# A change to a kernel

A Trainium2 kernel in raw Bass. Each change is traced through the code before it is run; then its result is given, and at the end why.

## The inputs

From the reference program:

~~~python
kernel_name = 'mk_rec_standalone_d1_rec_r8_9e02f9'
_drawn_inputs = setup_inputs
def setup_inputs(seed: int=0):
    np.random.seed(seed)
    _w = jnp.asarray
    def _rec_inputs():
        import jax
        import jax.numpy as jnp
        _rk = jax.random.key(seed)
        r_input_data = jax.random.uniform(jax.random.fold_in(_rk, 1), (512, 12500), jnp.float32, 0.0, 1)
        return r_input_data
    r_input_data = _rec_inputs()
    def _L0_rec_setup():
        import jax, jax.numpy as jnp
        import numpy as np
        B, N_DIMS, EMBED_DIM = (1024, 12500, 16)
        H1, H2 = (128, 64)
        def _xavier(key, shape):
            fan_in, fan_out = (shape[-1], shape[-2] if len(shape) > 1 else shape[-1])
            lim = jnp.sqrt(6.0 / (fan_in + fan_out)).astype(jnp.float32)
            return jax.random.uniform(key, shape, jnp.float32, -lim, lim)
        key = jax.random.key(seed)
        ks = jax.random.split(key, 9)
        input_data = jax.random.uniform(ks[0], (B, N_DIMS), jnp.float32)
        W_lin = _xavier(ks[1], (1, N_DIMS))
        b_lin = jnp.zeros((1,), jnp.float32)
        factors = _xavier(ks[2], (N_DIMS, EMBED_DIM))
        W1 = _xavier(ks[3], (H1, EMBED_DIM))
        b1 = jnp.zeros((H1,), jnp.float32)
        W2 = _xavier(ks[4], (H2, H1))
        b2 = jnp.zeros((H2,), jnp.float32)
        W3 = _xavier(ks[5], (1, H2))
        b3 = jnp.zeros((1,), jnp.float32)
        return {'input_data': input_data, 'W_lin': W_lin, 'b_lin': b_lin, 'factors': factors, 'W1': W1, 'b1': b1, 'W2': W2, 'b2': b2, 'W3': W3, 'b3': b3}
    _L0_rec_all = _L0_rec_setup()
    _L0_rec_in = {k: v for k, v in _L0_rec_all.items() if k in ('W_lin', 'b_lin', 'factors', 'W1', 'b1', 'W2', 'b2', 'W3', 'b3')}
    del _L0_rec_all
    return {'r_input_data': r_input_data, 'L0_rec_W_lin': _L0_rec_in['W_lin'], 'L0_rec_b_lin': _L0_rec_in['b_lin'], 'L0_rec_factors': _L0_rec_in['factors'], 'L0_rec_W1': _L0_rec_in['W1'], 'L0_rec_b1': _L0_rec_in['b1'], 'L0_rec_W2': _L0_rec_in['W2'], 'L0_rec_b2': _L0_rec_in['b2'], 'L0_rec_W3': _L0_rec_in['W3'], 'L0_rec_b3': _L0_rec_in['b3']}
def setup_inputs(seed=0):
    import zlib
    import numpy as np
    out = dict(_drawn_inputs(seed))
    spreads = {'L0_rec_b1': (0.0, 0.8), 'L0_rec_b2': (0.0, 2.0)}
    factors = {'L0_rec_W2': 4.205,
     'r_input_data': 3.761,
     'L0_rec_W_lin': 8.0,
     'L0_rec_factors': 4.932,
     'L0_rec_W1': 7.117}
    for name, (base, spread) in spreads.items():
        noise = np.random.default_rng([zlib.crc32(name.encode()), seed]).standard_normal(out[name].shape)
        drawn = base * np.exp(spread * noise) if base else spread * noise
        out[name] = jnp.asarray(drawn.astype(out[name].dtype))
    for name, factor in factors.items():
        out[name] = (out[name] * factor).astype(out[name].dtype)
    return out
~~~

## The kernel

This version passes the check below.

~~~python
from contextlib import ExitStack
import concourse.bass as bass
from concourse import mybir
F32 = mybir.dt.float32
BF16 = mybir.dt.bfloat16
ALU = mybir.AluOpType
ACT = mybir.ActivationFunctionType
AX_X = mybir.AxisListType.X
P = 128
B = 512
D = 12500
E = 16
H1, H2 = 128, 64
QUAD = 32
TILES = P // QUAD
BLOCK = B // TILES
HALF = B // 2
CHUNKS = -(-D // P)
W = E + 1
ROWS = W + 1
GROUP = TILES
GW = GROUP * W
XW = GROUP * B
ROW = XW + GW
STRIDE = -(-ROW // P) * P
RING = 4
LAPS = 6
GROUPS = LAPS * RING
HEAD = 2
ENDS = 4
assert (GROUPS - 1) * GROUP + HEAD + ENDS == CHUNKS
SHARE = XW * 5 // 8
EARLY = RING - 1
C_W1 = 0
C_W2 = C_W1 + H1
C_W3 = C_W2 + H2
C_B2 = C_W3 + 2
C_SUMS = C_B2 + 1
C_A = C_SUMS + 2
C_B = C_A + 1
C_PAIR = C_B + 1
C_ONE = C_PAIR + TILES
C_ALL = C_ONE + 1
FIRST = HEAD * B + GW + ENDS * W
END_W = (RING - 1) * STRIDE + ROW
SPACE = -(-(END_W + ENDS * W) // P) * P
ONE_LIN, ONE = 30, 31
def build(nc, groups, first, ends, params, out):
    with ExitStack() as ctx:
        def sb(name, shape, dt=F32):
            return ctx.enter_context(nc.sbuf_tensor(name, shape, dt))
        def psum(name, shape):
            return ctx.enter_context(nc.psum_tensor(name, shape, F32))
        def sem(name):
            return ctx.enter_context(nc.semaphore(name))
        fsqe = sb("fsqe", [P, ENDS, E])
        ge = sb("ge", [P, QUAD])
        xw = sb("xw", [P, SPACE])
        xe = sb("xe", [P, ENDS, B])
        sqe = sb("sqe", [P, ENDS, B])
        part = sb("part", [P, 2, B])
        sq = sb("sq", [P, RING, XW])
        fsq = sb("fsq", [P, RING, GROUP * E])
        gz = sb("gz", [P, RING, GROUP * ROWS])
        pick = sb("pick", [1, P], BF16)
        ones = sb("ones", [1, B], BF16)
        zeros = sb("zeros", [QUAD, B], BF16)
        warm = sb("warm", [P, 1])
        par = sb("par", [P, C_ALL])
        emb_sb = sb("emb_sb", [P, B])
        h1_sb = sb("h1_sb", [P, B])
        h2_sb = sb("h2_sb", [P, HALF])
        line = sb("line", [P, BLOCK])
        s2 = sb("s2", [P, BLOCK])
        sig = sb("sig", [P, BLOCK])
        y = sb("y", [P, BLOCK])
        emb = psum("emb", [P, B])
        h2 = psum("h2", [P, B])
        h1 = [psum(f"h1_{q}", [P, B]) for q in range(TILES)]
        sums = psum("sums", [P, B])
        fin = psum("fin", [P, B])
        loaded = [sem(f"loaded{r}") for r in range(RING)]
        par_loaded = sem("par_loaded")
        end_loaded = [sem(f"end_loaded{t}") for t in range(ENDS)]
        pick_cleared = sem("pick_cleared")
        inits_set = sem("inits_set")
        act_squared = sem("act_squared")
        dve_squared = sem("dve_squared")
        embedded = sem("embedded")
        squares_used = sem("squares_used")
        fsq_done = sem("fsq_done")
        g_done = sem("g_done")
        rest_zeroed = sem("rest_zeroed")
        end_fsq = sem("end_fsq")
        end_g = sem("end_g")
        end_squared = sem("end_squared")
        part_done = sem("part_done")
        ends_added = sem("ends_added")
        last_squared = sem("last_squared")
        emb_copied = [sem(f"emb_copied{q}") for q in range(TILES)]
        h1_done = sem("h1_done")
        h1_relu = [sem(f"h1_relu{q}") for q in range(TILES)]
        h2_done = sem("h2_done")
        h2_relu = sem("h2_relu")
        sums_done = sem("sums_done")
        line_done = sem("line_done")
        s2_done = sem("s2_done")
        fin_done = sem("fin_done")
        sig_done = sem("sig_done")
        y_done = sem("y_done")
        stored = sem("stored")
        def slot_row(r, a, b):
            at = (r - 1) % RING * STRIDE
            return xw[:, at + a:at + b]
        def factors(row):
            return row.rearrange("p (c k) -> p c k", k=W)[:, :, 0:E]
        def samples(r, a, b):
            return slot_row(r, a, b)
        end_weights = xw[:, END_W:END_W + ENDS * W]
        def quarter(q):
            return slice(q * BLOCK, (q + 1) * BLOCK)
        def squares_weights(r, c):
            return gz[:, r, c * ROWS:(c + 1) * ROWS]
        h2_bank = (h2, emb)
        def pair(k):
            return slice(k * BLOCK, (k + 1) * BLOCK)
        b2 = par[:, C_B2:C_B2 + 1]
        block = ctx.enter_context(nc.Block())
        @block.sync
        def _(sp):
            sp.dma_start(xw[:, END_W + ENDS * W - FIRST:END_W + ENDS * W], first).then_inc(loaded[0], 16)
            for n in range(1, GROUPS):
                if n >= RING:
                    sp.wait_ge(embedded, n - RING + 1)
                    sp.wait_ge(act_squared, n - RING + 2)
                    sp.wait_ge(dve_squared, n - RING + 2)
                sp.dma_start(slot_row(n % RING, 0, ROW), groups[n - 1, :, 0:ROW]).then_inc(loaded[n % RING], 16)
            for t in range(ENDS):
                sp.dma_start(xe[:, t, :], ends[t]).then_inc(end_loaded[t], 16)
            sp.dma_start(par[:, :], params).then_inc(par_loaded, 16)
            sp.wait_ge(y_done, 1)
            sp.dma_start(out.rearrange("(q b) -> q b", b=BLOCK), y[::QUAD, :]).then_inc(stored, 16)
            sp.wait_ge(stored, 16)
        @block.gpsimd
        def _(pool):
            nc.gpsimd.memset(samples(0, 0, XW - HEAD * B), 0.0).then_inc(rest_zeroed, 1)
            nc.gpsimd.memset(gz[:, EARLY, :], 0.0).then_inc(g_done, 1)
            nc.gpsimd.memset(gz[:, 0:EARLY, :], 0.0).then_inc(squares_used, EARLY)
            nc.gpsimd.memset(sq[:, RING - 1, SHARE:XW], 0.0).then_inc(dve_squared, 1)
        @block.scalar
        def _(act):
            nc.scalar.activation(warm[:, :], nc.const_aps.tensor(0.0, (P, 1), F32), ACT.Sigmoid)
            act.wait_ge(rest_zeroed, 1)
            act.wait_ge(act_squared, 1)
            with act.Fori(0, LAPS) as lap:
                for r in range(RING):
                    act.wait_ge(loaded[r], (lap + 1) * 16)
                    act.wait_ge(squares_used, lap * RING + r + 1)
                    nc.scalar.activation(sq[:, r, 0:SHARE], samples(r, 0, SHARE), ACT.Square).then_inc(act_squared, 1)
            for t in (1, 2):
                act.wait_ge(end_loaded[t], 16)
                nc.scalar.activation(sqe[:, t, :], xe[:, t, :], ACT.Square).then_inc(end_squared, 1)
            act.wait_ge(embedded, GROUPS + 1)
            for q in range(TILES):
                nc.scalar.copy(emb_sb[:, quarter(q)], emb[:, quarter(q)]).then_inc(emb_copied[q], 1)
            for q in (2, 3):
                act.wait_ge(h1_done, q + 1)
                nc.scalar.activation(h1_sb[:, quarter(q)], h1[q][:, 0:BLOCK], ACT.Relu).then_inc(h1_relu[q], 1)
            act.wait_ge(par_loaded, 16)
            for k in (0, 1):
                act.wait_ge(h2_done, 2 * k + 2)
                nc.scalar.activation(h2_sb[:, pair(k)], h2_bank[k][:, 0:BLOCK], ACT.Relu, bias=b2).then_inc(h2_relu, 1)
            act.wait_ge(fin_done, 1)
            nc.scalar.activation(sig[:, :], fin[:, 0:BLOCK], ACT.Sigmoid).then_inc(sig_done, 1)
        @block.vector
        def _(dve):
            def factor_squares(dst, f):
                return nc.vector.scalar_tensor_tensor(out=dst, in0=f, scalar=-0.5, in1=f, op0=ALU.mult, op1=ALU.mult)
            nc.vector.memset(zeros[:, :], 0.0).then_inc(inits_set, 1)
            nc.vector.memset(pick[:, :], 0.0).then_inc(pick_cleared, 1)
            nc.vector.memset(ones[:, :], 1.0).then_inc(inits_set, 1)
            dve.wait_ge(pick_cleared, 1)
            nc.vector.memset(pick[:, ONE_LIN:ONE + 1], 1.0).then_inc(inits_set, 1)
            nc.vector.memset(sq[:, RING - 1, 0:SHARE], 0.0).then_inc(act_squared, 1)
            dve.wait_ge(loaded[0], 16)
            factor_squares(fsqe[:, :, :], factors(end_weights)).then_inc(end_fsq, 1)
            dve.wait_ge(end_fsq, 1)
            nc.vector.tensor_reduce(ge[:, 0:ENDS], fsqe[:, :, :], AX_X, ALU.add).then_inc(end_g, 1)
            dve.wait_ge(rest_zeroed, 1)
            dve.wait_ge(g_done, 1)
            dve.wait_ge(dve_squared, 1)
            with dve.Fori(0, LAPS) as lap:
                for r in range(RING):
                    dve.wait_ge(loaded[r], (lap + 1) * 16)
                    dve.wait_ge(squares_used, lap * RING + r + 1)
                    slot = fsq[:, r, :].rearrange("p (c k) -> p c k", k=E)
                    factor_squares(slot, factors(slot_row(r, XW, ROW))).then_inc(fsq_done, 1)
                    dve.wait_ge(fsq_done, lap * RING + r + 1)
                    sums_at = gz[:, r, :].rearrange("p (c k) -> p c k", k=ROWS)[:, :, W]
                    nc.vector.tensor_reduce(sums_at, slot, AX_X, ALU.add).then_inc(g_done, 1)
                    x = samples(r, SHARE, XW)
                    nc.vector.tensor_tensor(sq[:, r, SHARE:XW], x, x, ALU.mult).then_inc(dve_squared, 1)
            def scaled(out, a, t, b, op):
                return nc.vector.scalar_tensor_tensor(out=out, in0=a, scalar=ge[:, t:t + 1], in1=b, op0=ALU.mult, op1=op)
            dve.wait_ge(end_loaded[0], 16)
            dve.wait_ge(end_g, 1)
            scaled(part[:, 0, :], xe[:, 0, :], 0, xe[:, 0, :], ALU.mult).then_inc(part_done, 1)
            dve.wait_ge(end_squared, 1)
            dve.wait_ge(part_done, 1)
            scaled(part[:, 1, :], sqe[:, 1, :], 1, part[:, 0, :], ALU.add).then_inc(ends_added, 1)
            dve.wait_ge(end_loaded[3], 16)
            scaled(sqe[:, 3, :], xe[:, 3, :], 3, xe[:, 3, :], ALU.mult).then_inc(last_squared, 1)
            for q in (0, 1):
                dve.wait_ge(h1_done, q + 1)
                nc.vector.tensor_scalar(h1_sb[:, quarter(q)], h1[q][:, 0:BLOCK], 0.0, None, ALU.max).then_inc(h1_relu[q], 1)
            dve.wait_ge(par_loaded, 16)
            dve.wait_ge(sums_done, 1)
            nc.vector.tensor_scalar(line[:, :], sums[:, 0:BLOCK], par[:, C_A:C_A + 1], par[:, C_B:C_B + 1],
                                    ALU.mult, ALU.add).then_inc(line_done, 1)
            dve.wait_ge(line_done, 1)
            nc.vector.tensor_tensor(s2[:, :], sums[:, 0:BLOCK], line[:, :], ALU.mult).then_inc(s2_done, 1)
            dve.wait_ge(sig_done, 1)
            nc.vector.tensor_scalar(y[:, :], sig[:, :], 5.0, 0.5, ALU.mult, ALU.add).then_inc(y_done, 1)
        @block.tensor
        def _(pe):
            def add(acc, weights, data):
                return nc.tensor.matmul(acc, weights, data, start=False, stop=True, skip_group_check=True)
            pe.wait_ge(inits_set, 3)
            for acc in (sums, fin):
                nc.tensor.matmul(acc[:, 0:BLOCK], zeros[:, 0:P], zeros[:, 0:BLOCK], start=True, stop=True)
            nc.tensor.matmul(emb[:, :], pick[:, :], ones[:, :], start=True, stop=True)
            def emb_products(r):
                for c in range(GROUP):
                    last = add(emb[QUAD * c:QUAD * c + W, :], slot_row(r, XW + c * W, XW + (c + 1) * W),
                               samples(r, c * B, (c + 1) * B))
                return last
            def square_products(r):
                for c in range(GROUP):
                    last = add(emb[QUAD * c:QUAD * c + ROWS, :], squares_weights(r, c), sq[:, r, c * B:(c + 1) * B])
                return last
            pe.wait_ge(rest_zeroed, 1)
            pe.wait_ge(squares_used, EARLY)
            with pe.Fori(0, LAPS) as lap:
                for r in range(RING):
                    pe.wait_ge(act_squared, lap * RING + r + 1)
                    pe.wait_ge(dve_squared, lap * RING + r + 1)
                    pe.wait_ge(g_done, lap * RING + r + 1)
                    square_products((r - 1) % RING).then_inc(squares_used, 1)
                    pe.wait_ge(loaded[r], (lap + 1) * 16)
                    emb_products(r).then_inc(embedded, 1)
            def by_quarters(acc, width, weights, data):
                for q in range(TILES):
                    last = add(acc[QUAD * q:QUAD * q + width, quarter(q)], weights, data[:, quarter(q)])
                return last
            def end_products(t):
                pe.wait_ge(end_loaded[t], 16)
                return by_quarters(emb, W, end_weights[:, t * W:(t + 1) * W], xe[:, t, :])
            def row_product(acc, weights, data, width=1):
                for q in range(TILES):
                    last = add(acc[QUAD * q:QUAD * q + width, 0:BLOCK], weights(q), data(q))
                return last
            def quarters(t):
                return lambda q: t[:, quarter(q)]
            def dense(acc, first, weights, units, data):
                for u in range(0, units, QUAD):
                    last = nc.tensor.matmul(acc[first + u:first + u + QUAD, 0:BLOCK],
                                            par[:, weights + u:weights + u + QUAD], data, start=True, stop=True)
                return last
            def first_layer(q):
                pe.wait_ge(emb_copied[q], 1)
                dense(h1[q], 0, C_W1, H1, emb_sb[:, quarter(q)]).then_inc(h1_done, 1)
            def second_layer(q):
                pe.wait_ge(h1_relu[q], 1)
                dense(h2_bank[q // 2], q % 2 * H2, C_W2, H2, h1_sb[:, quarter(q)]).then_inc(h2_done, 1)
            end_products(0)
            end_products(1)
            pe.wait_ge(act_squared, GROUPS + 1)
            pe.wait_ge(dve_squared, GROUPS + 1)
            pe.wait_ge(g_done, GROUPS + 1)
            square_products(RING - 1)
            end_products(2)
            end_products(3).then_inc(embedded, 1)
            pe.wait_ge(end_g, 1)
            pe.wait_ge(end_squared, 2)
            row_product(fin, lambda q: ge[:, 2:3], quarters(sqe[:, 2, :]))
            pe.wait_ge(par_loaded, 16)
            pe.wait_ge(ends_added, 1)
            row_product(fin, lambda q: par[:, C_ONE:C_ONE + 1], quarters(part[:, 1, :]))
            for q in range(TILES):
                first_layer(q)
            row_product(sums, lambda q: par[:, C_SUMS:C_SUMS + 2], quarters(emb_sb), 2).then_inc(sums_done, 1)
            for q in range(TILES):
                second_layer(q)
            pe.wait_ge(last_squared, 1)
            row_product(fin, lambda q: par[:, C_ONE:C_ONE + 1], quarters(sqe[:, 3, :]))
            pe.wait_ge(s2_done, 1)
            row_product(fin, lambda q: par[:, C_PAIR + q:C_PAIR + q + 1], lambda q: s2[:, :])
            pe.wait_ge(h2_relu, 2)
            row_product(fin, lambda q: par[:, C_W3 + q % 2:C_W3 + q % 2 + 1],
                        lambda q: h2_sb[:, pair(q // 2)]).then_inc(fin_done, 1)
def kernel(r_input_data, L0_rec_W_lin, L0_rec_b_lin, L0_rec_factors, L0_rec_W1, L0_rec_b1,
           L0_rec_W2, L0_rec_b2, L0_rec_W3, L0_rec_b3):
    import numpy as np
    import concourse.bacc as bacc
    from concourse.bass_utils import run_bass_kernel_spmd
    xt = np.asarray(r_input_data).T
    weights = np.concatenate([np.asarray(L0_rec_factors), np.asarray(L0_rec_W_lin).T], axis=1)
    looped = (GROUPS - 1) * GROUP * P
    full = looped + ENDS * P
    groups = np.zeros((GROUPS - 1, P, STRIDE), np.float32)
    groups[:, :, 0:XW] = xt[:looped].reshape(GROUPS - 1, GROUP, P, B).transpose(0, 2, 1, 3).reshape(GROUPS - 1, P, XW)
    groups[:, :, XW:ROW] = weights[:looped].reshape(GROUPS - 1, GROUP, P, W).transpose(0, 2, 1, 3).reshape(GROUPS - 1, P, GW)
    ends = np.ascontiguousarray(xt[looped:full]).reshape(ENDS, P, B)
    first = np.zeros((P, FIRST), np.float32)
    first[:, FIRST - ENDS * W:FIRST] = weights[looped:full].reshape(ENDS, P, W).transpose(1, 0, 2).reshape(P, ENDS * W)
    params = np.zeros((P, C_ALL), np.float32)
    for q in range(0, P, QUAD):
        params[q:q + E, C_W1:C_W1 + H1] = np.asarray(L0_rec_W1).T
        params[q:q + E, C_SUMS] = 1
        params[q + E:q + ROWS, C_SUMS + 1] = 1
        params[q, C_A] = 0.5
        params[q + 1, C_B] = 1
        params[q:q + 2, C_PAIR + q // QUAD] = 1
    params[ONE, C_W1:C_W1 + H1] = np.asarray(L0_rec_b1)
    params[:, C_W2:C_W2 + H2] = np.asarray(L0_rec_W2).T
    for h in range(2):
        params[h * H2:(h + 1) * H2, C_W3 + h] = np.asarray(L0_rec_W3)[0]
        params[h * H2:(h + 1) * H2, C_B2] = np.asarray(L0_rec_b2)
    params[ONE_LIN, C_SUMS + 1] = np.asarray(L0_rec_b_lin)[0]
    params[ONE, C_SUMS + 1] = np.asarray(L0_rec_b3)[0]
    params[:, C_ONE] = 1
    for c in range(HEAD):
        x, w = xt[full + c * P:full + (c + 1) * P], weights[full + c * P:full + (c + 1) * P]
        at = HEAD * B + (GROUP - HEAD + c) * W
        first[:len(x), c * B:(c + 1) * B] = x
        first[:len(x), at:at + W] = w
    nc = bacc.Bacc("TRN2", target_bir_lowering=False, num_devices=1)
    arrays = {"groups": groups, "first": first, "ends": ends, "params": params}
    args = [nc.dram_tensor(name, a.shape, F32, kind="ExternalInput").ap() for name, a in arrays.items()]
    args.append(nc.dram_tensor("out", (B,), F32, kind="ExternalOutput").ap())
    build(nc, *args)
    return run_bass_kernel_spmd(nc, [arrays], core_ids=[0]).results[0]["out"]
~~~

## The check

Each version is built for the chip and then run in the instruction-level simulator with its race detector on. The run must end, and the outputs must be finite and agree with the reference within bounds. A version can fail by a data race, a semaphore race, a deadlock, NaN or inf, wrong values, a read of memory that it has not written, or a refusal by the build. The simulator fills memory that was never written with NaN and refuses most reads of bytes that still belong to an earlier tile.

## Change 1, to the kernel above

~~~diff
--- before.py
+++ after.py
@@ -22,15 +22,16 @@
 GW = GROUP * W
 XW = GROUP * B
 ROW = XW + GW
-STRIDE = -(-ROW // P) * P
-RING = 4
-LAPS = 6
-GROUPS = LAPS * RING
+PAIR = 2 * ROW
+RING = 3
+LAPS = 4
+PAIRS = LAPS * RING
+GROUPS = 2 * PAIRS
 HEAD = 2
 ENDS = 4
 assert (GROUPS - 1) * GROUP + HEAD + ENDS == CHUNKS
 SHARE = XW * 5 // 8
-EARLY = RING - 1
+EARLY = 1
 C_W1 = 0
 C_W2 = C_W1 + H1
 C_W3 = C_W2 + H2
@@ -41,11 +42,10 @@
 C_PAIR = C_B + 1
 C_ONE = C_PAIR + TILES
 C_ALL = C_ONE + 1
-FIRST = HEAD * B + GW + ENDS * W
-END_W = (RING - 1) * STRIDE + ROW
-SPACE = -(-(END_W + ENDS * W) // P) * P
+FIRST = HEAD * B + GW + ROW + ENDS * W
+END_W = RING * PAIR
 ONE_LIN, ONE = 30, 31
-def build(nc, groups, first, ends, params, out):
+def build(nc, first, pairs, lasts, ends, params, out):
     with ExitStack() as ctx:
         def sb(name, shape, dt=F32):
             return ctx.enter_context(nc.sbuf_tensor(name, shape, dt))
@@ -55,13 +55,13 @@
             return ctx.enter_context(nc.semaphore(name))
         fsqe = sb("fsqe", [P, ENDS, E])
         ge = sb("ge", [P, QUAD])
-        xw = sb("xw", [P, SPACE])
+        xw = sb("xw", [P, END_W + ENDS * W])
         xe = sb("xe", [P, ENDS, B])
         sqe = sb("sqe", [P, ENDS, B])
         part = sb("part", [P, 2, B])
-        sq = sb("sq", [P, RING, XW])
-        fsq = sb("fsq", [P, RING, GROUP * E])
-        gz = sb("gz", [P, RING, GROUP * ROWS])
+        sq = sb("sq", [P, 2, XW])
+        fsq = sb("fsq", [P, 2, GROUP * E])
+        gz = sb("gz", [P, 2, GROUP * ROWS])
         pick = sb("pick", [1, P], BF16)
         ones = sb("ones", [1, B], BF16)
         zeros = sb("zeros", [QUAD, B], BF16)
@@ -80,6 +80,8 @@
         sums = psum("sums", [P, B])
         fin = psum("fin", [P, B])
         loaded = [sem(f"loaded{r}") for r in range(RING)]
+        last_loaded = sem("last_loaded")
+        seconds = sem("seconds")
         par_loaded = sem("par_loaded")
         end_loaded = [sem(f"end_loaded{t}") for t in range(ENDS)]
         pick_cleared = sem("pick_cleared")
@@ -109,32 +111,38 @@
         sig_done = sem("sig_done")
         y_done = sem("y_done")
         stored = sem("stored")
-        def slot_row(r, a, b):
-            at = (r - 1) % RING * STRIDE
+        def pair_row(r, a, b):
+            at = (r - 1) % RING * PAIR
             return xw[:, at + a:at + b]
+        def slot_row(g, a, b):
+            return pair_row(g // 2, g % 2 * ROW + a, g % 2 * ROW + b)
         def factors(row):
             return row.rearrange("p (c k) -> p c k", k=W)[:, :, 0:E]
-        def samples(r, a, b):
-            return slot_row(r, a, b)
         end_weights = xw[:, END_W:END_W + ENDS * W]
         def quarter(q):
             return slice(q * BLOCK, (q + 1) * BLOCK)
         def squares_weights(r, c):
             return gz[:, r, c * ROWS:(c + 1) * ROWS]
         h2_bank = (h2, emb)
-        def pair(k):
+        def couple(k):
             return slice(k * BLOCK, (k + 1) * BLOCK)
         b2 = par[:, C_B2:C_B2 + 1]
         block = ctx.enter_context(nc.Block())
         @block.sync
         def _(sp):
             sp.dma_start(xw[:, END_W + ENDS * W - FIRST:END_W + ENDS * W], first).then_inc(loaded[0], 16)
-            for n in range(1, GROUPS):
+            for n in range(1, PAIRS):
+                r = n % RING
                 if n >= RING:
-                    sp.wait_ge(embedded, n - RING + 1)
-                    sp.wait_ge(act_squared, n - RING + 2)
-                    sp.wait_ge(dve_squared, n - RING + 2)
-                sp.dma_start(slot_row(n % RING, 0, ROW), groups[n - 1, :, 0:ROW]).then_inc(loaded[n % RING], 16)
+                    used = 2 * (n - RING + 1)
+                    sp.wait_ge(embedded, used)
+                    sp.wait_ge(act_squared, used + 1)
+                    sp.wait_ge(dve_squared, used + 1)
+                if n < PAIRS - 1:
+                    sp.dma_start(pair_row(r, 0, PAIR), pairs[n - 1]).then_inc(loaded[r], 16)
+                else:
+                    sp.dma_start(pair_row(r, 0, ROW), lasts[0]).then_inc(loaded[r], 16)
+                    sp.dma_start(pair_row(r, ROW, PAIR), lasts[1]).then_inc(last_loaded, 16)
             for t in range(ENDS):
                 sp.dma_start(xe[:, t, :], ends[t]).then_inc(end_loaded[t], 16)
             sp.dma_start(par[:, :], params).then_inc(par_loaded, 16)
@@ -143,20 +151,28 @@
             sp.wait_ge(stored, 16)
         @block.gpsimd
         def _(pool):
-            nc.gpsimd.memset(samples(0, 0, XW - HEAD * B), 0.0).then_inc(rest_zeroed, 1)
-            nc.gpsimd.memset(gz[:, EARLY, :], 0.0).then_inc(g_done, 1)
-            nc.gpsimd.memset(gz[:, 0:EARLY, :], 0.0).then_inc(squares_used, EARLY)
-            nc.gpsimd.memset(sq[:, RING - 1, SHARE:XW], 0.0).then_inc(dve_squared, 1)
+            nc.gpsimd.memset(slot_row(0, 0, XW - HEAD * B), 0.0).then_inc(rest_zeroed, 1)
+            nc.gpsimd.memset(gz[:, 1, :], 0.0).then_inc(g_done, 1)
+            nc.gpsimd.memset(gz[:, 0, :], 0.0).then_inc(squares_used, EARLY)
+            nc.gpsimd.memset(sq[:, 1, SHARE:XW], 0.0).then_inc(dve_squared, 1)
+            for n in range(PAIRS - 1):
+                pool.wait_ge(loaded[n % RING], (n // RING + 1) * 16)
+                pool.sem_inc(seconds, 1)
+            pool.wait_ge(last_loaded, 16)
+            pool.sem_inc(seconds, 1)
         @block.scalar
         def _(act):
             nc.scalar.activation(warm[:, :], nc.const_aps.tensor(0.0, (P, 1), F32), ACT.Sigmoid)
             act.wait_ge(rest_zeroed, 1)
             act.wait_ge(act_squared, 1)
             with act.Fori(0, LAPS) as lap:
-                for r in range(RING):
-                    act.wait_ge(loaded[r], (lap + 1) * 16)
-                    act.wait_ge(squares_used, lap * RING + r + 1)
-                    nc.scalar.activation(sq[:, r, 0:SHARE], samples(r, 0, SHARE), ACT.Square).then_inc(act_squared, 1)
+                for g in range(2 * RING):
+                    if g % 2 == 0:
+                        act.wait_ge(loaded[g // 2], (lap + 1) * 16)
+                    else:
+                        act.wait_ge(seconds, lap * RING + g // 2 + 1)
+                    act.wait_ge(squares_used, lap * 2 * RING + g)
+                    nc.scalar.activation(sq[:, g % 2, 0:SHARE], slot_row(g, 0, SHARE), ACT.Square).then_inc(act_squared, 1)
             for t in (1, 2):
                 act.wait_ge(end_loaded[t], 16)
                 nc.scalar.activation(sqe[:, t, :], xe[:, t, :], ACT.Square).then_inc(end_squared, 1)
@@ -169,7 +185,7 @@
             act.wait_ge(par_loaded, 16)
             for k in (0, 1):
                 act.wait_ge(h2_done, 2 * k + 2)
-                nc.scalar.activation(h2_sb[:, pair(k)], h2_bank[k][:, 0:BLOCK], ACT.Relu, bias=b2).then_inc(h2_relu, 1)
+                nc.scalar.activation(h2_sb[:, couple(k)], h2_bank[k][:, 0:BLOCK], ACT.Relu, bias=b2).then_inc(h2_relu, 1)
             act.wait_ge(fin_done, 1)
             nc.scalar.activation(sig[:, :], fin[:, 0:BLOCK], ACT.Sigmoid).then_inc(sig_done, 1)
         @block.vector
@@ -181,7 +197,7 @@
             nc.vector.memset(ones[:, :], 1.0).then_inc(inits_set, 1)
             dve.wait_ge(pick_cleared, 1)
             nc.vector.memset(pick[:, ONE_LIN:ONE + 1], 1.0).then_inc(inits_set, 1)
-            nc.vector.memset(sq[:, RING - 1, 0:SHARE], 0.0).then_inc(act_squared, 1)
+            nc.vector.memset(sq[:, 1, 0:SHARE], 0.0).then_inc(act_squared, 1)
             dve.wait_ge(loaded[0], 16)
             factor_squares(fsqe[:, :, :], factors(end_weights)).then_inc(end_fsq, 1)
             dve.wait_ge(end_fsq, 1)
@@ -190,16 +206,19 @@
             dve.wait_ge(g_done, 1)
             dve.wait_ge(dve_squared, 1)
             with dve.Fori(0, LAPS) as lap:
-                for r in range(RING):
-                    dve.wait_ge(loaded[r], (lap + 1) * 16)
-                    dve.wait_ge(squares_used, lap * RING + r + 1)
-                    slot = fsq[:, r, :].rearrange("p (c k) -> p c k", k=E)
-                    factor_squares(slot, factors(slot_row(r, XW, ROW))).then_inc(fsq_done, 1)
-                    dve.wait_ge(fsq_done, lap * RING + r + 1)
-                    sums_at = gz[:, r, :].rearrange("p (c k) -> p c k", k=ROWS)[:, :, W]
+                for g in range(2 * RING):
+                    if g % 2 == 0:
+                        dve.wait_ge(loaded[g // 2], (lap + 1) * 16)
+                    else:
+                        dve.wait_ge(seconds, lap * RING + g // 2 + 1)
+                    dve.wait_ge(squares_used, lap * 2 * RING + g)
+                    slot = fsq[:, g % 2, :].rearrange("p (c k) -> p c k", k=E)
+                    factor_squares(slot, factors(slot_row(g, XW, ROW))).then_inc(fsq_done, 1)
+                    dve.wait_ge(fsq_done, lap * 2 * RING + g + 1)
+                    sums_at = gz[:, g % 2, :].rearrange("p (c k) -> p c k", k=ROWS)[:, :, W]
                     nc.vector.tensor_reduce(sums_at, slot, AX_X, ALU.add).then_inc(g_done, 1)
-                    x = samples(r, SHARE, XW)
-                    nc.vector.tensor_tensor(sq[:, r, SHARE:XW], x, x, ALU.mult).then_inc(dve_squared, 1)
+                    x = slot_row(g, SHARE, XW)
+                    nc.vector.tensor_tensor(sq[:, g % 2, SHARE:XW], x, x, ALU.mult).then_inc(dve_squared, 1)
             def scaled(out, a, t, b, op):
                 return nc.vector.scalar_tensor_tensor(out=out, in0=a, scalar=ge[:, t:t + 1], in1=b, op0=ALU.mult, op1=op)
             dve.wait_ge(end_loaded[0], 16)
@@ -229,25 +248,33 @@
             for acc in (sums, fin):
                 nc.tensor.matmul(acc[:, 0:BLOCK], zeros[:, 0:P], zeros[:, 0:BLOCK], start=True, stop=True)
             nc.tensor.matmul(emb[:, :], pick[:, :], ones[:, :], start=True, stop=True)
-            def emb_products(r):
+            def emb_products(r, g):
+                g += 2 * r
                 for c in range(GROUP):
-                    last = add(emb[QUAD * c:QUAD * c + W, :], slot_row(r, XW + c * W, XW + (c + 1) * W),
-                               samples(r, c * B, (c + 1) * B))
-                return last
-            def square_products(r):
+                    last = add(emb[QUAD * c:QUAD * c + W, :], slot_row(g, XW + c * W, XW + (c + 1) * W),
+                               slot_row(g, c * B, (c + 1) * B))
+                return last
+            def square_products(g):
                 for c in range(GROUP):
-                    last = add(emb[QUAD * c:QUAD * c + ROWS, :], squares_weights(r, c), sq[:, r, c * B:(c + 1) * B])
+                    last = add(emb[QUAD * c:QUAD * c + ROWS, :], squares_weights(g, c), sq[:, g, c * B:(c + 1) * B])
                 return last
             pe.wait_ge(rest_zeroed, 1)
             pe.wait_ge(squares_used, EARLY)
-            with pe.Fori(0, LAPS) as lap:
-                for r in range(RING):
-                    pe.wait_ge(act_squared, lap * RING + r + 1)
-                    pe.wait_ge(dve_squared, lap * RING + r + 1)
-                    pe.wait_ge(g_done, lap * RING + r + 1)
-                    square_products((r - 1) % RING).then_inc(squares_used, 1)
-                    pe.wait_ge(loaded[r], (lap + 1) * 16)
-                    emb_products(r).then_inc(embedded, 1)
+            with pe.Fori(0, LAPS) as lap, pe.Fori(0, RING) as turn:
+                for g in range(2):
+                    pair = lap * RING + turn
+                    pe.wait_ge(act_squared, pair * 2 + g + 1)
+                    pe.wait_ge(dve_squared, pair * 2 + g + 1)
+                    pe.wait_ge(g_done, pair * 2 + g + 1)
+                    square_products(1 - g).then_inc(squares_used, 1)
+                    if g == 1:
+                        pe.wait_ge(seconds, pair + 1)
+                    slot = pe.to_reg(turn)
+                    for r in range(RING):
+                        with pe.If_eq(slot, r):
+                            if g == 0:
+                                pe.wait_ge(loaded[r], (lap + 1) * 16)
+                            emb_products(r, g).then_inc(embedded, 1)
             def by_quarters(acc, width, weights, data):
                 for q in range(TILES):
                     last = add(acc[QUAD * q:QUAD * q + width, quarter(q)], weights, data[:, quarter(q)])
@@ -277,7 +304,7 @@
             pe.wait_ge(act_squared, GROUPS + 1)
             pe.wait_ge(dve_squared, GROUPS + 1)
             pe.wait_ge(g_done, GROUPS + 1)
-            square_products(RING - 1)
+            square_products(1)
             end_products(2)
             end_products(3).then_inc(embedded, 1)
             pe.wait_ge(end_g, 1)
@@ -297,7 +324,7 @@
             row_product(fin, lambda q: par[:, C_PAIR + q:C_PAIR + q + 1], lambda q: s2[:, :])
             pe.wait_ge(h2_relu, 2)
             row_product(fin, lambda q: par[:, C_W3 + q % 2:C_W3 + q % 2 + 1],
-                        lambda q: h2_sb[:, pair(q // 2)]).then_inc(fin_done, 1)
+                        lambda q: h2_sb[:, couple(q // 2)]).then_inc(fin_done, 1)
 def kernel(r_input_data, L0_rec_W_lin, L0_rec_b_lin, L0_rec_factors, L0_rec_W1, L0_rec_b1,
            L0_rec_W2, L0_rec_b2, L0_rec_W3, L0_rec_b3):
     import numpy as np
@@ -307,11 +334,14 @@
     weights = np.concatenate([np.asarray(L0_rec_factors), np.asarray(L0_rec_W_lin).T], axis=1)
     looped = (GROUPS - 1) * GROUP * P
     full = looped + ENDS * P
-    groups = np.zeros((GROUPS - 1, P, STRIDE), np.float32)
+    groups = np.zeros((GROUPS - 1, P, ROW), np.float32)
     groups[:, :, 0:XW] = xt[:looped].reshape(GROUPS - 1, GROUP, P, B).transpose(0, 2, 1, 3).reshape(GROUPS - 1, P, XW)
     groups[:, :, XW:ROW] = weights[:looped].reshape(GROUPS - 1, GROUP, P, W).transpose(0, 2, 1, 3).reshape(GROUPS - 1, P, GW)
+    pairs = groups[1:-2].reshape(PAIRS - 2, 2, P, ROW).transpose(0, 2, 1, 3).reshape(PAIRS - 2, P, PAIR)
+    lasts = groups[-2:]
     ends = np.ascontiguousarray(xt[looped:full]).reshape(ENDS, P, B)
     first = np.zeros((P, FIRST), np.float32)
+    first[:, FIRST - ENDS * W - ROW:FIRST - ENDS * W] = groups[0]
     first[:, FIRST - ENDS * W:FIRST] = weights[looped:full].reshape(ENDS, P, W).transpose(1, 0, 2).reshape(P, ENDS * W)
     params = np.zeros((P, C_ALL), np.float32)
     for q in range(0, P, QUAD):
@@ -335,7 +365,8 @@
         first[:len(x), c * B:(c + 1) * B] = x
         first[:len(x), at:at + W] = w
     nc = bacc.Bacc("TRN2", target_bir_lowering=False, num_devices=1)
-    arrays = {"groups": groups, "first": first, "ends": ends, "params": params}
+    arrays = {"first": first, "pairs": np.ascontiguousarray(pairs), "lasts": np.ascontiguousarray(lasts), "ends": ends,
+              "params": params}
     args = [nc.dram_tensor(name, a.shape, F32, kind="ExternalInput").ap() for name, a in arrays.items()]
     args.append(nc.dram_tensor("out", (B,), F32, kind="ExternalOutput").ap())
     build(nc, *args)
~~~

### Trace

1. The hunks in order.
 - Constants: `RING = 3`, `LAPS = 4`, `PAIR = 2 * ROW`, `EARLY = 1`, new `FIRST` and `END_W`.
 - Buffers: `xw` resized; `sq`, `fsq`, `gz` go from four slots to two.
 - Semaphores: `last_loaded` and `seconds` are new.
 - Helpers: `pair_row` and `slot_row(g)`; `pair` renamed to `couple`.
 - SP: pairs are loaded, the last one in two DMAs.
 - Pool: memsets are re-indexed, then a loop relays `loaded` into `seconds`.
 - ACT and DVE: six groups per lap, with `squares_used` waits of `lap * 2 * RING + g`.
 - PE: nested `Fori` with `If_eq`; `square_products(1 - g)`.
 - Tail: `square_products(1)`.
 - Host: `pairs`, `lasts`, `first` are built anew.

2. Sizes. W = 17, GW = 68, XW = 2048, ROW = 2116, PAIR = 4232. PAIRS = 12 and GROUPS = 24, so the assertion holds: 23*4 + 2 + 4 = 98 = ceil(12500/128). `xw` holds 12696 + 68 = 12764 words. The old one held over 8700, so it grows by about 16 KB, while `sq` shrinks by 16 KB. Space is no concern.

3. Does the first DMA land correctly? FIRST = 1024 + 68 + 2116 + 68 = 3276, so the start is 12764 - 3276 = 9488. Pair 0 sits at (0-1)%3 = 2, base 8464. Group 0 is 8464..10580, and its head samples begin at 8464 + 1024 = 9488. Group 1 is 10580..12696, then the end weights. The host puts `groups[0]` at column 3276 - 68 - 2116 = 1092, after 1024 + 68. The Pool memset covers 8464..9488, disjoint from the DMA. The layout agrees.

4. Host arrays. `groups` has 23 entries; `groups[1:-2]` has 20, which makes ten pairs for n = 1..10, and `lasts` has two for n = 11. The indices fit.

5. SP reuse of `xw`. For n = 3, `used` = 2: `embedded` >= 2 means groups 0 and 1 were multiplied, and `act_squared` >= 3 means the preset plus groups 0 and 1. The DVE count is the same, and its in-order squares come after the factor reads. For n = 11, `used` = 18, which covers groups 16 and 17 of pair 8, the previous tenant of slot r = 2. Overwriting is ordered.

6. Load semaphores. `loaded[0]`, `loaded[1]` and `loaded[2]` each receive four completions of 16, matching `(lap + 1) * 16`. Can pair 3 raise `loaded[0]` before Pool has passed its wait for 16? Pair 3 needs `embedded` >= 2, and PE's group 1 needs `seconds` >= 1, which Pool gives after that wait. The same chain holds for every pair. `seconds` ends at 12, the last one after `last_loaded`; the last wait is 3*3 + 2 + 1 = 12. No ambiguity is found.

7. Does the first DVE write to `gz[:, 0]` follow Pool's zeroing? At G = 0 the wait is `squares_used >= 0`, which passes at once. However DVE has waited for `dve_squared` >= 1, given by Pool's fourth memset, issued after the one for `gz[:, 0, :]`. The Trainium skill's GPSIMD reference says each core takes its next instruction after finishing its own share, and completion needs all eight cores, so the fourth memset's completion covers the third. This order is indirect but holds.

8. Count `squares_used` against PE. Let k be the PE iteration, k = `pair * 2 + g`. At k it runs `square_products(1 - g)`, so k = 0 reads buffer 1 (the zero preset), k = 1 reads buffer 0 (group 0), k = 2 reads buffer 1 (group 1). Iteration k reads the squares of group k - 1. Pool contributes `EARLY` = 1, so after iteration k the value is k + 2.

9. What does a producer need? Group G writes `sq[:, G % 2]`, whose previous contents are group G - 2, read by PE iteration G - 1. That read is finished when the value is (G - 1) + 2 = G + 1. The changed wait is `act.wait_ge(squares_used, lap * 2 * RING + g)`, that is G. The value is one short. In the old code iteration k ended at k + 4, group G needed iteration G - 3, value G + 1, and the wait was `lap * RING + r + 1` = G + 1, exact.

10. First trip: G = 1. ACT waits for `seconds` >= 1, met once the first DMA landed and Pool relayed it, and for `squares_used` >= 1, met by Pool's memset alone. It then writes `sq[:, 1, 0:SHARE]`. PE iteration 0 reads the whole of `sq[:, 1]` through `square_products(1)`, having waited only for the presets. Does another wait order them? ACT's earlier waits are `rest_zeroed`, `act_squared` >= 1 and `loaded[0]`; none comes from PE. PE's read could fall on either side of the write.

11. Middle trip: G = 7, lap 1, g = 1. The wait is `squares_used` >= 7, which iteration 5 gives, having read group 4 from buffer 0. ACT then writes buffer 1, which still holds group 5, due to be read in iteration 6. Could the load of pair 3 supply the order? Of PE's counts it waits for `embedded` >= 2 only. Last trip: G = 23 waits for 23, given by iteration 21 after reading group 20, while group 21 in buffer 1 is read in iteration 22. Again nothing orders them.

12. DVE carries the same value. Its `tensor_reduce` writes column W of `gz[:, g % 2]` and its `tensor_tensor` writes `sq[:, g % 2, SHARE:XW]`, both while PE may be reading that buffer. `fsq` is used by DVE only, under `fsq_done`.

13. Remaining places. The tail `square_products(1)` reads group 23, in buffer 1, after counts of 25: right. PE's `slot` comparison picks the branch r = `turn`, and `emb_products` forms 2r + g, giving the right rows. No cycle appears, since the waits are looser than before. Builder support for nested `Fori`, `If_eq`, `to_reg` and `sem_inc` cannot be judged from the printed lines.

14. Weighing: the short wait leaves ACT and DVE writes to `sq` and `gz` unordered with PE reads from G = 1 on. The race exists in the ordering itself, on every lap; wrong sums would be only its possible consequence. A builder refusal is a smaller possibility. The forecast is a data race, first on `sq[:, 1]` or `gz[:, 1]`.

Verdict before the run: it fails with a data race (chance of passing: 4 in 100).

### Result

The version failed with a data race.

~~~text
RaceCondition: Single-core race (core 0)
WRITE(sq) without proper synchronization with prior op READ(sq) which is PE instruction #4, but this WRITE is only synchronized with PE instructions through #0.
Prior Instruction I-340 :  PE Matmult wait:S[g_done]>=R[PE_tmp_335] out=[dt.float32@emb_set:[[512, 18], [1, 512]]] in=[dt.float32@sq_set+2048:[[4096, 128], [1, 512]], dt.float32@gz_set+72:[[144, 128], [1, 18]]] start_tensor_calc=False stop_tensor_calc=True tile_size=(128, 32) tile_position=(0, 0) 
Current Instruction I-159 : ACT Activation wait:S[squares_used]>=R[Activation_tmp_156] out=[dt.float32@sq_set+2048:[[4096, 128], [1, 1280]]] in=[dt.float32@xw_set+10580:[[12764, 128], [1, 1280]], 0, 1, 0] func=ActivationFunctionType.Square  update:S[act_squared]++1
~~~

## Trying a fix

Step 9 found it; step 10 gives this trip. In the message, PE #4 reads `sq` at 2048 with `gz` at 72, both buffer 1; ACT's `squares_used` wait covers PE only through #0. Both producers, ACT and DVE, need G + 1, the count that PE iteration G - 1 gives.

~~~diff
--- before.py
+++ after.py
@@ -172,5 +172,5 @@
                     else:
                         act.wait_ge(seconds, lap * RING + g // 2 + 1)
-                    act.wait_ge(squares_used, lap * 2 * RING + g)
+                    act.wait_ge(squares_used, lap * 2 * RING + g + 1)
                     nc.scalar.activation(sq[:, g % 2, 0:SHARE], slot_row(g, 0, SHARE), ACT.Square).then_inc(act_squared, 1)
             for t in (1, 2):
@@ -212,5 +212,5 @@
                     else:
                         dve.wait_ge(seconds, lap * RING + g // 2 + 1)
-                    dve.wait_ge(squares_used, lap * 2 * RING + g)
+                    dve.wait_ge(squares_used, lap * 2 * RING + g + 1)
                     slot = fsq[:, g % 2, :].rearrange("p (c k) -> p c k", k=E)
                     factor_squares(slot, factors(slot_row(g, XW, ROW))).then_inc(fsq_done, 1)
~~~

Group G now waits for PE iteration G - 1, the last reader of its `sq` and `gz` buffer. At G = 0 Pool's memset supplies 1; at G = 1 iteration 0 needs only presets before giving 2, and the last wait, 24, comes from iteration 22. PE needs group G - 1 only at iteration G, so no cycle forms. What remains is a fault in the `seconds` relay or the `If_eq` branches hidden by the early stop; the counts speak against one. Chance of passing: 91 in 100.

The patched version passed the check.

The run confirms that both waits, patched together, pass the check; neither hunk was tested alone, and the patched version was not run on a chip. This cures the fault: each writer of `sq` and `gz` now waits for the last PE read of its buffer. It keeps the whole change. The printed code shows no other place to mend.

## Why change 1 failed

The rule comes from the code: with two buffers, group G may write buffer `G % 2` only after the PE iteration that reads group G-2 there. In the original kernel four buffers and `EARLY` = 3 gave k+4, and `lap * RING + r + 1` equalled the needed G+1.

A chip would be exposed too: the Trainium skill's overview says engines run in parallel and synchronize only through semaphores. Whether a given run goes wrong depends on timing (not run).

The trace in hindsight. The forecast was right, and by the real cause. Steps 8 and 9 decided it, step 10 named the pair that the message reports, and these steps hold.

One reason in step 13 is false: the waits are not looser than before. Value G comes from iteration G-2, where the old wait for G+1 needed only iteration G-3, and the `seconds` waits are new. Its conclusion that no cycle appears stands: the patched version waits for one more and still ran to its end.

Step 13 left builder support for nested `Fori`, `If_eq`, `to_reg` and `sem_inc` open; both versions were built and reached the simulator, which settles it. The pass also agrees, in the simulator, with the layout, relay and tail checks in steps 3 to 7 and 13. The DVE race of step 12 was not separately reported; the second hunk, the same edit on DVE, removes it.

To carry over. When a change resizes a ring of buffers or alters the initial credit on its semaphore, recompute for one group the value that the reader's last use of that buffer leaves, and compare it with every writer's wait; check the first group that credit alone could release.
